# A change to a kernel

A Trainium2 kernel in Tile. Each change is traced through the code before it is run; then its result is given, and at the end why.

## The inputs

From the reference program:

~~~python
kernel_name = 'mk_seq_preln_d1_jaxref_r4_021d00'
~~~

The reference program's inputs, by name, type and shape:

~~~text
L0_attn_x: float32 [4, 2048, 256]
L0_attn_w_qkv: float32 [768, 256]
L0_attn_b_qkv: float32 [768]
L0_attn_w_o: float32 [256, 256]
L0_attn_b_o: float32 [256]
L0_ffn_w_gate: float32 [8, 256]
L0_ffn_w1: float32 [8, 256, 128]
L0_ffn_w2: float32 [8, 128, 256]
L0_ffn_w3: float32 [8, 256, 128]
L0_ffn_sw1: float32 [256, 256]
L0_ffn_sw2: float32 [256, 256]
L0_ffn_sw3: float32 [256, 256]
L0_ffn_expert_bias: float32 [8]
~~~

## The kernel

This version passes the check below.

~~~python
from contextlib import ExitStack
from collections import deque
import numpy as np
import concourse.bass as bass
import concourse.tile as tile
from concourse import mybir
F32 = mybir.dt.float32
F32R = mybir.dt.float32r
BF16 = mybir.dt.bfloat16
AF = mybir.ActivationFunctionType
ALU = mybir.AluOpType
AX = mybir.AxisListType
PSUM = bass.MemoryType.PSUM
DRAM = bass.MemoryType.DRAM
P = 128
D = 256
H = 16
C = 16
E = 8
HID = 128
QC = 512
TQ = QC // P
VW = 4 * (C + 1) + 15
EPS = 1e-5
SCALE = 1.0 / 16.0
BIG = 3e38
PACE = 0.55
CHAIN = 1
LWAIT = 1
PAT = ("S M1 X S M1 A M1 L X M1",)
def const_array(rows):
    cols, at, parts = {}, 0, []
    def put(name, a):
        nonlocal at
        a = np.broadcast_to(np.asarray(a, np.float32), (P, np.shape(a)[-1]))
        cols[name] = (at, at + a.shape[1])
        parts.append(a)
        at += a.shape[1]
    i = np.arange(P)
    put("ident", np.eye(P))
    put("ones", np.ones((P, P)))
    e = np.arange(E)
    put("tri8", (e[None, :] < e[:, None]).astype(np.float32).reshape(1, -1))
    g = np.arange(4)
    put("tri4", (g[None, :] < g[:, None]).astype(np.float32).reshape(1, -1))
    nt = rows // P
    put("rows", (2 * (np.arange(nt)[None, :, None] * P + i[:, None, None]) + np.arange(2)[None, None, :]).reshape(P, -1))
    return np.ascontiguousarray(np.concatenate(parts, 1)), cols
def pad_array(L):
    pad = np.zeros((32, L), np.float32)
    pad[15] = 1.0
    return pad
def body(tc, B, L, cols, x, wqkv, bqk, bst, bv, wo, bo, wg, w1, w2, w3, sw1, sw2, sw3, ebias, cst, pad, out):
    nc = tc.nc
    V, S, G, T = nc.vector, nc.scalar, nc.gpsimd, nc.tensor
    nchunk = B * L // QC
    NT = B * L // P
    NK = L // P
    NKC = L // QC
    NPER = L // QC
    MXS = 2 * 4 * 2 * NKC // NK
    ctx = ExitStack()
    pool = lambda name, bufs=1, space=None: ctx.enter_context(
        tc.tile_pool(name=name, bufs=bufs, **({"space": space} if space else {})))
    cp = pool("const")
    sb = pool("sb")
    ps_st = pool("ps_st", 2, PSUM)
    ps_av = pool("ps_av", 1, PSUM)
    ps_m = pool("ps_m", 3, PSUM)
    dr = pool("dr", 1, DRAM)
    r2 = lambda a: a.rearrange("p a b -> p (a b)")
    def mtile(name):
        return ps_m.tile([P, 512], F32, tag="m", name=name)
    NOSYNC = mybir.DependencyInfo(mybir.DependencyClass.NoSync, mybir.DependencyReason.DATA)
    chain = [None]
    def core(ins):
        if CHAIN and chain[0] is not None:
            tc.add_manual_dep(ins.ins, chain[0], NOSYNC, reason="order")
        chain[0] = ins.ins.name
    def rows(t, c):
        return t[c * QC:(c + 1) * QC, :].rearrange("(t p) d -> p t d", p=P)
    def xtile(name):
        return sb.tile([P, TQ, D], F32, tag="x", name=name, bufs=3)
    def f4(name, dt=F32):
        return sb.tile([P, 2, QC], dt, tag="f4", name=name, bufs=3)
    def hl(name):
        return [sb.tile([P, 2, QC], F32R, tag="hl", name=f"{name}{q}", bufs=4) for q in "hl"]
    xin = {}
    def load_x(ch):
        xin[ch] = xtile(f"x_{ch}")
        nc.sync.dma_start(xin[ch], rows(x, ch))
    load_x(0)
    cs = cp.tile([P, cst.shape[1]], F32, tag="cs", name="cs")
    nc.scalar.dma_start(cs, cst)
    K = {n: cs[:, a:b] for n, (a, b) in cols.items()}
    ident = K["ident"]
    def weight(name, src, early=False):
        n = src.shape[1]
        tmp = sb.tile([P, 2, n], F32, tag="et" if early else "sth", name=f"wt_{name}", bufs=6 if early else 2)
        (nc.scalar if early else nc.sync).dma_start(tmp, src.rearrange("(t p) n -> p t n", p=P))
        h, l = [cp.tile([P, 2, n], F32R, tag=f"{name}{q}", name=f"{name}{q}") for q in "hl"]
        S.copy(r2(h), r2(tmp))
        V.tensor_tensor(r2(l), r2(tmp), r2(h).bitcast(F32), ALU.subtract)
        return h, l
    b_qk = cp.tile([P, 4], F32, tag="b_qk", name="b_qk")
    nc.scalar.dma_start(b_qk, bqk)
    w_k = weight("w_k", wqkv[:, 256:512], True)
    w_q = weight("w_q", wqkv[:, 0:256], True)
    b_st = cp.tile([P, 6], F32, tag="b_st", name="b_st")
    nc.scalar.dma_start(b_st, bst)
    w_v = weight("w_v", wqkv[:, 512:768], True)
    def small(name, src, shape):
        t = cp.tile(shape, F32, tag=name, name=name)
        nc.scalar.dma_start(t, src)
        return t
    def mm3(o, lhs, rhs, lsl, rsl):
        k = 0
        for t in range(2):
            for a, b in ((0, 0), (0, 1), (1, 0)):
                T.matmul(o, lhs[a][:, t, lsl], rhs[b][:, t, rsl], start=k == 0, stop=k == 5)
                k += 1
    kst = [cp.tile([P, L], F32R, tag=f"kst{i}", name=f"kst{i}") for i in range(4)]
    qst = [cp.tile([P, QC], F32R, tag=f"qst{i}", name=f"qst{i}") for i in range(6)]
    kd = [dr.tile([H, 64, L], F32, tag=f"kd{i}", name=f"kd{i}") for i in range(2)]
    qd = [dr.tile([H, 64, L], F32, tag=f"qd{i}", name=f"qd{i}") for i in range(2)]
    vd = [dr.tile([P, 4, NK, VW], F32, tag=f"vd{i}", name=f"vd{i}") for i in range(2)]
    ad = [dr.tile([H, 32, L], F32, tag=f"ad{i}", name=f"ad{i}") for i in range(2)]
    resd = dr.tile([B * L, D], F32, tag="resd", name="resd")
    nhalf = cp.tile([P, TQ], F32, tag="nhalf", name="nhalf")
    V.memset(nhalf, -0.5)
    def fill_rows(t, r0, h0, h1, tok=slice(0, L)):
        src = pad[r0:r0 + 16, tok]
        nc.sync.dma_start(t[h0:h1, 48:64, tok], src.unsqueeze(0).broadcast_to([h1 - h0, 16, src.shape[1]]))
    def layernorm(X, Y, name):
        st = sb.tile([P, TQ, 6], F32, tag="bnst", name=f"st_{name}", bufs=2)
        mv = sb.tile([P, TQ, 2], F32, tag="bnmv", name=f"mv_{name}", bufs=2)
        rs = sb.tile([P, 2, TQ], F32, tag="bnrs", name=f"rs_{name}", bufs=2)
        for i in range(TQ):
            V.bn_stats(st[:, i, :], X[:, i, :])
            V.bn_aggr(mv[:, i, :], st[:, i, :])
            yield
        V.tensor_scalar(rs[:, 0, :], mv[:, :, 1], EPS, None, ALU.add)
        G.tensor_tensor(rs[:, 0, :], rs[:, 0, :], nhalf, ALU.pow)
        yield
        V.scalar_tensor_tensor(rs[:, 1, :], mv[:, :, 0], -1.0, rs[:, 0, :], ALU.mult, ALU.mult)
        yield
        for i in range(TQ):
            S.activation(Y[:, i, :], X[:, i, :], AF.Identity, scale=rs[:, 0, i:i + 1], bias=rs[:, 1, i:i + 1])
            if i % 2:
                yield
    def to_channels(src, name, keep=None, alloc=None, fast=False):
        f = keep if keep is not None or fast else f4(f"f_{name}")
        h, l = hl(f"t_{name}")
        for c in range(2):
            pt = (alloc or mtile)(f"pt_{name}{c}")
            for i in range(TQ):
                T.transpose(pt[:, i * P:(i + 1) * P], src[:, i, c * P:(c + 1) * P], ident)
            if fast:
                S.copy(h[:, c, :], pt)
                V.tensor_tensor(l[:, c, :], pt, h[:, c, :].bitcast(F32), ALU.subtract)
                if keep is not None:
                    S.copy(f[:, c, :], pt)
            else:
                S.copy(f[:, c, :], pt)
                S.copy(h[:, c, :], f[:, c, :])
                G.tensor_tensor(l[:, c, :], f[:, c, :], h[:, c, :].bitcast(F32), ALU.subtract)
            yield
        return h, l
    mark = {}
    def wait(n):
        for _ in range(n):
            yield
    xTs = {}
    def qk_proj(b, c, m, alloc=None, fast=False):
        n = f"{b}_{c}_{m}"
        xT = xTs[b, c]
        w = w_k if m >= 2 else w_q
        tok = slice(c * QC, (c + 1) * QC)
        pp = (alloc or mtile)(f"pp_{n}")
        mm3(pp, w, xT, slice((m % 2) * P, (m % 2 + 1) * P), slice(0, QC))
        hi = sb.tile([P, QC], F32R, tag="hi", name=f"hi_{n}", bufs=2)
        lo = sb.tile([P, QC], F32R, tag="lo", name=f"lo_{n}", bufs=2)
        if fast:
            S.activation(hi, pp, AF.Identity, bias=b_qk[:, m:m + 1])
            V.scalar_tensor_tensor(lo, pp, b_qk[:, m:m + 1], hi.bitcast(F32), ALU.add, ALU.subtract)
        else:
            f = sb.tile([P, QC], F32, tag="qkf", name=f"qkf_{n}", bufs=2)
            S.activation(f, pp, AF.Identity, bias=b_qk[:, m:m + 1])
            S.copy(hi, f)
            mark["G"] = G.tensor_tensor(lo, f, hi.bitcast(F32), ALU.subtract).ins
        h0 = 8 * (m % 2)
        dst = (kd if m >= 2 else qd)[b % 2]
        for r, src in enumerate((hi, hi, lo) if m >= 2 else (hi, lo, hi)):
            nc.sync.dma_start(dst[h0:h0 + 8, 16 * r:16 * r + 16, tok], src.bitcast(F32))
    def v_proj(b, c, half, alloc=None):
        n = f"{b}_{c}_{half}"
        xT = xTs[b, c]
        pv = (alloc or mtile)(f"pv_{n}")
        for j in range(2):
            i = 2 * half + j
            mm3(pv[:, j * D:(j + 1) * D], xT, w_v, slice(i * P, (i + 1) * P), slice(0, D))
        vt = sb.tile([P, 4, 2, VW], F32, tag="vt", name=f"vt_{n}", bufs=2)
        G.memset(vt, 1.0)
        for j in range(2):
            S.copy(vt[:, :, j, 0:68].rearrange("p g (h c) -> p g h c", c=17)[:, :, :, 0:16],
                   pv[:, j * D:(j + 1) * D].rearrange("p (g h c) -> p g h c", g=4, c=16))
        k0 = c * TQ + 2 * half
        nc.sync.dma_start(vd[b % 2][:, :, k0:k0 + 2, :], vt)
    xls = {}
    def norm(b, c):
        n = f"{b}_{c}"
        xls[b, c] = sb.tile([P, TQ, D], F32, tag="xn", name=f"xl_{n}", bufs=2)
        yield from layernorm(xin[b * NPER + c], xls[b, c], f"a{n}")
    def turn(b, c, alloc=None, fast=False):
        xTs[b, c] = yield from to_channels(xls[b, c], f"x{b}_{c}", alloc=alloc, fast=fast)
    def residual(b, c):
        ch = b * NPER + c
        X, xl = xin.pop(ch), xls.pop((b, c))
        for i in range(TQ):
            G.tensor_tensor(X[:, i, :], X[:, i, :], xl[:, i, :], ALU.add)
            G.tensor_tensor(X[:, i, :], X[:, i, :], b_o, ALU.add)
            yield
        nc.sync.dma_start(rows(resd, ch), X)
    def qkv(b, c):
        load_x(b * NPER + c)
        yield
        yield from norm(b, c)
        yield from turn(b, c)
        yield
        for m in (2, 3, 0, 1):
            qk_proj(b, c, m)
            yield
        for half in range(2):
            v_proj(b, c, half)
            yield
        yield from residual(b, c)
        del xTs[b, c]
    oh = cp.tile([P, NT, 2, E], BF16, tag="oh", name="oh")
    wgt = cp.tile([P, NT, 2], F32, tag="wgt", name="wgt")
    def route(ch, x2T):
        n = f"{ch}"
        r = lambda nm, shape, dt=F32: sb.tile(shape, dt, tag="r_" + nm, name=f"{nm}_{n}", bufs=1)
        lgT = mtile(f"lgT_{n}")
        for t in range(2):
            for i in range(TQ):
                T.matmul(lgT[32 * i:32 * i + 32, 0:P], w_g[:, t, :], x2T[:, t, i * P:(i + 1) * P],
                         start=t == 0, stop=t == 1, tile_position=(0, 32 * i))
        lgs = r("lgs", [P, P])
        S.copy(lgs, lgT[:, 0:P])
        yield
        lg = mtile(f"lg_{n}")
        T.transpose(lg[:, 0:P], lgs, ident)
        l3 = lg[:, 0:P].rearrange("p (t e) -> p t e", e=32)[:, :, 0:E]
        b3 = lambda a, w=E: a.unsqueeze(2).broadcast_to([P, TQ, w])
        mx = r("mx", [P, TQ])
        V.tensor_reduce(mx, l3, AX.X, ALU.max)
        sc = r("sc", [P, TQ, E])
        V.tensor_tensor(sc, l3, b3(mx), ALU.subtract)
        S.activation(sc, sc, AF.Exp)
        yield
        sm = r("sm", [P, TQ])
        V.tensor_reduce(sm, sc, AX.X, ALU.add)
        V.reciprocal(sm, sm)
        V.tensor_tensor(sc, sc, b3(sm), ALU.mult)
        sel = r("sel", [P, TQ, E])
        V.tensor_tensor(sel, sc, e_b.unsqueeze(1).broadcast_to([P, TQ, E]), ALU.add)
        gs = r("gs", [P, TQ, 4])
        s4 = sel.rearrange("p t (g k) -> p t g k", k=2)
        V.tensor_tensor(gs, s4[:, :, :, 0], s4[:, :, :, 1], ALU.add)
        yield
        def rank(val, w, tri, nm):
            gt = r("gt" + nm, [P, TQ, w, w])
            eq = r("eq" + nm, [P, TQ, w, w])
            rk = r("rk" + nm, [P, TQ, w])
            a = val.unsqueeze(2).broadcast_to([P, TQ, w, w])
            o = val.unsqueeze(3).broadcast_to([P, TQ, w, w])
            V.tensor_tensor(gt, a, o, ALU.is_gt)
            V.tensor_tensor(eq, a, o, ALU.is_equal)
            V.tensor_tensor(eq, eq, tri.rearrange("p (a b) -> p a b", a=w).unsqueeze(1).broadcast_to([P, TQ, w, w]), ALU.mult)
            yield
            V.tensor_tensor(gt, gt, eq, ALU.add)
            V.tensor_reduce(rk, gt, AX.X, ALU.add)
            return rk
        rg = yield from rank(gs, 4, K["tri4"], "4")
        kp = r("kp", [P, TQ, 4])
        V.tensor_scalar(kp, rg, 1.5, None, ALU.is_lt)
        k8 = r("k8", [P, TQ, 4, 2])
        V.tensor_tensor(k8, s4, kp.unsqueeze(3).broadcast_to([P, TQ, 4, 2]), ALU.mult)
        kn = r("kn", [P, TQ, 4])
        V.tensor_scalar(kn, kp, -1.0, BIG, ALU.add, ALU.mult)
        V.tensor_tensor(k8, k8, kn.unsqueeze(3).broadcast_to([P, TQ, 4, 2]), ALU.add)
        yield
        rk = yield from rank(k8.rearrange("p t g k -> p t (g k)"), E, K["tri8"], "8")
        yield
        tsl = slice(ch * TQ, (ch + 1) * TQ)
        tm = r("tm", [P, TQ, 2, E])
        for j in range(2):
            V.tensor_scalar(oh[:, tsl, j, :], rk, float(j), None, ALU.is_equal)
        V.tensor_tensor(tm, oh[:, tsl], sc.unsqueeze(2).broadcast_to([P, TQ, 2, E]), ALU.mult)
        V.tensor_reduce(wgt[:, tsl, :], tm, AX.X, ALU.add)
        yield
    ah = cp.tile([P, 2, HID], F32R, tag="ah", name="ah")
    al = cp.tile([P, 2, HID], F32R, tag="al", name="al")
    abT = cp.tile([P, E, 8], F32, tag="abT", name="abT")
    acc8 = cp.tile([8, D], F32, tag="acc8", name="acc8")
    x8 = cp.tile([P, 2, 8], F32, tag="x8", name="x8")
    def tables():
        with tc.issue_after(mark["G"]):
            G.memset(ah.bitcast(F32), 0.0)
            G.memset(al.bitcast(F32), 0.0)
        aT = sb.tile([P, 2, E, 8], F32, tag="aT8", name="aT8", bufs=1)
        bT = sb.tile([P, E, 8], F32, tag="bT8", name="bT8", bufs=1)
        wes = {}
        def load(e):
            wes[e] = sb.tile([P, 2, 2, HID], F32, tag="sth", name=f"we_{e}", bufs=2)
            for q in range(2):
                nc.sync.dma_start(wes[e][:, q], (w1, w3)[q][e].rearrange("(t p) n -> p t n", p=P))
        load(0)
        for e in range(E):
            if e + 1 < E:
                load(e + 1)
            yield from wait(3)
            pa = mtile(f"ta{e}")
            for q in range(2):
                for t in range(2):
                    T.matmul(pa[:, 8 * q:8 * q + 8], wes[e][:, q, t, :], x8[:, t, :], start=t == 0, stop=t == 1)
            S.copy(aT[:, 0, e, :], pa[:, 0:8])
            S.copy(bT[:, e, :], pa[:, 8:16])
        yield
        G.tensor_copy(aT[:, 1], aT[:, 0])
        G.tensor_tensor(abT, bT, aT[:, 0], ALU.mult)
        yield from wait(2)
        pt = mtile("tb")
        T.transpose(pt[:, 0:P], aT.rearrange("p d e j -> p (d e j)"), ident)
        for d in range(2):
            r0 = 64 * d
            S.copy(ah[r0:r0 + 64, d, :], pt[r0:r0 + 64, 0:P])
            V.tensor_tensor(al[r0:r0 + 64, d, :], pt[r0:r0 + 64, 0:P], ah[r0:r0 + 64, d, :].bitcast(F32), ALU.subtract)
        yield
    def moe():
        r = lambda nm, shape, dt=F32: sb.tile(shape, dt, tag="m_" + nm, name=f"m_{nm}", bufs=1)
        big = lambda nm, shape: sb.tile(shape, F32, tag="x", name=f"m_{nm}", bufs=3)
        cs_ = r("cs", [P, E])
        V.tensor_reduce(cs_, oh.rearrange("p t s e -> p e (t s)"), AX.X, ALU.add)
        pc = mtile("m_pc")
        T.matmul(pc[:, 0:E], K["ones"], cs_, start=True, stop=True)
        st = r("st", [P, 2, E + 1])
        G.memset(st, 0.0)
        V.tensor_copy(st[:, 0, 1:E + 1], pc[:, 0:E])
        cur = 0
        for d in (1, 2, 4):
            o, c = st[:, 1 - cur], st[:, cur]
            V.tensor_copy(o[:, 0:d + 1], c[:, 0:d + 1])
            V.tensor_tensor(o[:, d + 1:], c[:, d + 1:], c[:, 1:E + 1 - d], ALU.add)
            cur = 1 - cur
        cum = st[:, cur]
        NR = 2 * NT
        of = oh.rearrange("p t s e -> p (t s) e")
        wf = wgt.rearrange("p t s -> p (t s)")
        wsq = r("wsq", [P, NR])
        G.tensor_tensor(wsq, wf, wf, ALU.mult)
        oj = big("oj", [P, NR, E])
        G.tensor_tensor(oj, of, wsq.unsqueeze(2).broadcast_to([P, NR, E]), ALU.mult)
        ge = sb.tile([P, NR, E + 1], F32, tag="vst", name="m_ge", bufs=2)
        V.tensor_tensor(ge, K["rows"].unsqueeze(2).broadcast_to([P, NR, E + 1]),
                        cum.unsqueeze(1).broadcast_to([P, NR, E + 1]), ALU.is_ge)
        oe = big("oe", [P, NR, E])
        V.tensor_tensor(oe, ge[:, :, 0:E], ge[:, :, 1:E + 1], ALU.subtract)
        w_2 = [sb.tile([P, 4, D], F32, tag="x1", name=f"m_w2{h}", bufs=2) for h in range(2)]
        for h in range(2):
            nc.sync.dma_start(w_2[h], w2[4 * h:4 * h + 4].rearrange("e p n -> p e n"))
        yield
        pg = ps_av.tile([P, QC], F32, tag="av", name="pg")
        GR = 8
        NG = NR // GR
        ows, oTs, ths = {}, {}, {}
        def pick(g):
            sl = slice(g * GR, (g + 1) * GR)
            ob = sb.tile([P, GR, E, 8], BF16, tag="vt", name=f"ob_{g}", bufs=2)
            ow = ows[g] = sb.tile([P, GR, E, 8], F32, tag=("qkf", "lo")[g % 2], name=f"ow_{g}", bufs=2)
            ee = oe[:, sl, :].unsqueeze(3).broadcast_to([P, GR, E, 8])
            V.tensor_tensor(ob, ee, of[:, sl, :].unsqueeze(2).broadcast_to([P, GR, E, 8]), ALU.mult)
            G.tensor_tensor(ow, ee, oj[:, sl, :].unsqueeze(2).broadcast_to([P, GR, E, 8]), ALU.mult)
            pt = mtile(f"mo_{g}")
            obf = ob.rearrange("p r e j -> p (r e j)")
            for q in range(GR // 2):
                T.matmul(pt[:, q * P:(q + 1) * P], obf[:, q * P:(q + 1) * P], identb, start=True, stop=True)
            oT = oTs[g] = sb.tile([P, GR // 2, P], F32R, tag="hi", name=f"oT_{g}", bufs=2)
            V.tensor_copy(r2(oT), pt)
        def hidden(g):
            oT = oTs.pop(g)
            pu = ps_st.tile([P, 2, QC], F32, tag="st", name=f"mu_{g}")
            for q in range(4):
                for h, a in enumerate((ah, al)):
                    T.matmul(pu[:, q // 2, (q % 2) * 256:(q % 2 + 1) * 256], oT[:, q, :], r2(a), start=h == 0, stop=h == 1)
            th = ths[g] = sb.tile([P, GR, HID], F32, tag="et", name=f"mth_{g}", bufs=6)
            r0 = g * GR
            for q in range(4):
                S.activation(th[:, q, :], pu[:, 0, q * HID:(q + 1) * HID], AF.Sigmoid, scale=wf[:, r0 + q:r0 + q + 1])
            V.tensor_tensor(th[:, 4:8, :], pu[:, 1, :].rearrange("p (q h) -> p q h", q=4),
                            wf[:, r0 + 4:r0 + 8].unsqueeze(2).broadcast_to([P, 4, HID]), ALU.mult)
            S.activation(r2(th[:, 4:8, :]), r2(th[:, 4:8, :]), AF.Sigmoid)
        def gather(g):
            th, ow = ths.pop(g), ows.pop(g)
            for q in range(GR):
                ri = g * GR + q
                T.matmul(pg[:, 0:64], th[:, q, :], ow[:, q].rearrange("p e j -> p (e j)"),
                         start=ri == 0, stop=ri == NR - 1)
        for g in range(NG + 2):
            if g < NG:
                pick(g)
            if 1 <= g <= NG:
                hidden(g - 1)
            if g >= 2:
                gather(g - 2)
            yield
        gb = r("gb", [P, E, 8])
        V.tensor_tensor(gb, pg[:, 0:64].rearrange("p (e j) -> p e j", e=E), abT, ALU.mult)
        pr = mtile("m_pr")
        for e in range(E):
            T.matmul(pr[0:8, 0:D], gb[:, e, :], w_2[e // 4][:, e % 4, :], start=e == 0, stop=e == E - 1)
        V.tensor_tensor(acc8, pr[0:8, 0:D], acc8, ALU.add)
        nc.sync.dma_start(out[0:8, :], acc8)
        yield
    def heads_in(b, c, nh, aT, ahl, eng, lag):
        n = f"{b}_{c}"
        w = H * QC // P
        s1 = sb.tile([P, w], F32, tag="s1", name=f"s1_{n}", bufs=1)[0:nh * QC // w, :]
        tok = slice(c * QC, (c + 1) * QC)
        nc.sync.dma_start(s1, ad[b % 2][0:nh, 16, tok].rearrange("h (a n) -> h a n", n=w))
        parts = [(t, min(P, 16 * nh - P * t)) for t in range(2) if 16 * nh > P * t]
        for t, np_ in parts:
            nc.sync.dma_start(aT[0:np_, t, :], ad[b % 2][8 * t:8 * t + np_ // 16, 0:16, tok])
        yield from wait(1 + lag)
        V.reciprocal(s1, s1)
        rd = dr.tile([H * QC], F32, tag="rd", name=f"rd_{n}", bufs=2)
        nc.sync.dma_start(rd[0:nh * QC].rearrange("(p n) -> p n", n=w), s1)
        rb = f4(f"rb_{n}")
        for t, np_ in parts:
            nc.sync.dma_start(rb[0:np_, t, :], rd[8 * t * QC:(8 * t + np_ // 16) * QC].rearrange("(h q) -> h q", q=QC)
                              .unsqueeze(1).broadcast_to([np_ // 16, 16, QC]))
        yield from wait(3 + lag)
        for t, np_ in parts:
            eng.tensor_tensor(aT[0:np_, t, :], aT[0:np_, t, :], rb[0:np_, t, :], ALU.mult)
            S.copy(ahl[0][0:np_, t, :], aT[0:np_, t, :])
            eng.tensor_tensor(ahl[1][0:np_, t, :], aT[0:np_, t, :], ahl[0][0:np_, t, :].bitcast(F32), ALU.subtract)
    def post_a(b, c, ahl=None):
        ch = b * NPER + c
        n = f"{b}_{c}"
        fast = ahl is not None
        R = xtile(f"res_{n}")
        nc.sync.dma_start(R, rows(resd, ch))
        if not fast:
            ahl = hl(f"at_{n}")
            yield from heads_in(b, c, H, f4(f"aT_{n}"), ahl, G, 3 if b == B - 1 else 0)
            yield from wait(2)
        x1 = sb.tile([P, TQ, D], F32, tag="x1", name=f"x1_{n}", bufs=2)
        for half in range(2):
            po = mtile(f"po_{n}_{half}")
            for j in range(2):
                i = 2 * half + j
                mm3(po[:, j * D:(j + 1) * D], ahl, W["w_o"], slice(i * P, (i + 1) * P), slice(0, D))
            V.tensor_tensor(r2(x1[:, 2 * half:2 * half + 2, :]), po, r2(R[:, 2 * half:2 * half + 2, :]), ALU.add)
            yield
        x2 = sb.tile([P, TQ, D], F32, tag="xn", name=f"x2_{n}", bufs=2)
        yield from layernorm(x1, x2, f"b{n}")
        x2T = f4(f"x2T_{n}")
        x2hl = yield from to_channels(x2, f"x2{n}", keep=x2T, fast=fast)
        return ch, n, x1, x2T, x2hl
    last = {}
    def post_first(b, c):
        n = f"{b}_{c}l"
        last["ahl"] = hl(f"at_{n}")
        yield from heads_in(b, c, H - 4, f4(f"aT_{n}"), last["ahl"], G, 3)
    def last_heads(ao):
        pt = mtile("lh0")
        for i in range(TQ):
            T.transpose(pt[:, i * P:(i + 1) * P], ao[:, i * P:(i + 1) * P], ident)
        p4 = pt.rearrange("p (t h w) -> p t h w", t=TQ, w=32)
        rc = sb.tile([P, TQ, 4], F32, tag="rc", name="rc", bufs=1)
        at = sb.tile([P, TQ, P], F32, tag="qkf", name="lh_at", bufs=2)
        G.memset(at, 0.0)
        V.reciprocal(rc, p4[:, :, :, 16])
        V.tensor_tensor(at[:, :, 64:].rearrange("p t (h c) -> p t h c", c=16), p4[:, :, :, 0:16],
                        rc.unsqueeze(3).broadcast_to([P, TQ, 4, 16]), ALU.mult)
        pt = mtile("lh1")
        for i in range(TQ):
            T.transpose(pt[:, i * P:(i + 1) * P], at[:, i, :], ident)
        h, l = last["ahl"]
        S.copy(h[64:, 1, :], pt[64:, :])
        V.tensor_tensor(l[64:, 1, :], pt[64:, :], h[64:, 1, :].bitcast(F32), ALU.subtract)
    def post_b(ch, n, x1, x2T, x2hl, rt, eng=G):
        hT = f4(f"hT_{n}")
        hhl = hl(f"hT_{n}")
        for m in range(2):
            pa = mtile(f"pa_{n}_{m}")
            mm3(pa, W["s_1"], x2hl, slice(m * P, (m + 1) * P), slice(0, QC))
            th = sb.tile([P, QC], F32, tag="sth", name=f"th_{n}_{m}", bufs=2)
            S.activation(th, pa, AF.Tanh, scale=0.5)
            if eng is G:
                yield
            V.scalar_tensor_tensor(th, th, 1.0, pa, ALU.add, ALU.mult)
            yield
            next(rt, None)
            yield
            pb = mtile(f"pb_{n}_{m}")
            mm3(pb, W["s_3"], x2hl, slice(m * P, (m + 1) * P), slice(0, QC))
            V.scalar_tensor_tensor(hT[:, m, :], pb, 0.5, th, ALU.mult, ALU.mult)
            S.copy(hhl[0][:, m, :], hT[:, m, :])
            eng.tensor_tensor(hhl[1][:, m, :], hT[:, m, :], hhl[0][:, m, :].bitcast(F32), ALU.subtract)
            yield
            next(rt, None)
            yield
        yield
        for half in range(2):
            pd = mtile(f"pd_{n}_{half}")
            for j in range(2):
                i = 2 * half + j
                mm3(pd[:, j * D:(j + 1) * D], hhl, W["s_2"], slice(i * P, (i + 1) * P), slice(0, D))
            xv = r2(x1[:, 2 * half:2 * half + 2, :])
            V.tensor_tensor(xv, pd, xv, ALU.add)
            yield
        if ch == 0:
            S.copy(acc8, x1[0:8, 0, :])
            nc.sync.dma_start(out[8:P, :], x1[8:P, 0, :])
            nc.sync.dma_start(out[P:QC, :].rearrange("(t p) d -> p t d", p=P), x1[:, 1:, :])
        else:
            nc.sync.dma_start(rows(out, ch), x1)
    def both(a, b):
        live = [a, b]
        while live:
            for g in list(live):
                try:
                    next(g)
                except StopIteration:
                    live.remove(g)
            yield
    def post(b, c):
        end = b * NPER + c == nchunk - 1
        p = yield from post_a(b, c, last.get("ahl") if end else None)
        ch, x2T = p[0], p[3]
        rt = route(ch, x2T)
        next(rt)
        if ch == 0:
            G.tensor_copy(x8, x2T[:, :, 0:8])
            if B == 1:
                queue.append(tables())
        if not end:
            yield
            yield from post_b(*p, rt)
            yield from rt
        else:
            for _ in rt:
                pass
            yield from both(moe(), post_b(*p, iter(()), V))
    queue = deque()
    def pump(k=1):
        while k > 0 and queue:
            try:
                next(queue[0])
                k -= 1
            except StopIteration:
                queue.popleft()
    def drain(gen=None):
        while queue and (gen is None or gen in queue):
            pump()
    units = [(b, g, c) for b in range(B - 1) for g in range(4) for c in range(NPER)]
    units += [(B - 1, g, c) for h in range(2) for g in range(4) for c in range(h * NPER // 2, (h + 1) * NPER // 2)]
    fresh = [u == 0 or units[u][:2] != units[u - 1][:2] for u in range(len(units))]
    kset = np.cumsum(fresh) - 1
    vst = {}
    def kq(u, p):
        return kst[2 * int(kset[u] % 2) + p], qst[2 * (u % 3) + p]
    def load_k(u, cols):
        b, g, c = units[u]
        for p in range(2):
            h = 4 * g + 2 * p
            nc.sync.dma_start(kq(u, p)[0][:, cols].bitcast(F32), kd[b % 2][h:h + 2, :, cols].rearrange("h r n -> (h r) n"))
    def load_unit(u, keys=True):
        b, g, c = units[u]
        for p in range(2):
            h = 4 * g + 2 * p
            nc.sync.dma_start(kq(u, p)[1].bitcast(F32),
                              qd[b % 2][h:h + 2, :, c * QC:(c + 1) * QC].rearrange("h r n -> (h r) n"))
        if keys and fresh[u]:
            load_k(u, slice(0, L))
    def load_v(u):
        b, g, c = units[u]
        if fresh[u]:
            vst[kset[u]] = sb.tile([P, NK, VW], F32, tag="vst", name=f"vst_{kset[u]}", bufs=2)
            mark["D"] = nc.sync.dma_start(vst[kset[u]], vd[b % 2][:, g]).ins
    later = deque()
    qz = []
    def mx_stream():
        for u in range(len(units)):
            ms = sb.tile([P, 4, TQ, NKC], F32, tag="ms", name=f"ms_{u}", bufs=2)
            for kc in range(NKC):
                for p in range(2):
                    kt_, qt_ = kq(u, p)
                    for qt in range(TQ):
                        for j in range(2):
                            pm = mtile(f"mx_{u}_{kc}{p}{qt}{j}")
                            r0 = 64 * j
                            keys = slice(kc * QC, (kc + 1) * QC)
                            if u == 0:
                                T.matmul(pm, qz[p][:, j, qt * P:(qt + 1) * P], kt_[:, keys], start=True, stop=True)
                            else:
                                core(T.matmul(pm, qt_[r0:r0 + 63, qt * P:(qt + 1) * P], kt_[r0:r0 + 63, keys],
                                              start=True, stop=True))
                            mark["V"] = V.tensor_reduce(ms[:, 2 * p + j, qt, kc:kc + 1], pm, AX.X, ALU.max).ins
                            if (p, qt, kc, j) == (1, TQ - 1, NKC - 1, 1):
                                finish_mx(u, ms)
                            yield
    def finish_mx(u, ms):
        mm = sb.tile([P, 4 * TQ], F32, tag="mm", name=f"mm_{u}", bufs=2)
        V.tensor_reduce(mm, ms.rearrange("p h q k -> p (h q) k"), AX.X, ALU.max)
        def tr():
            pt = mtile(f"mt_{u}")
            ins = T.transpose(pt[0:4 * TQ, 0:P], mm, ident).ins
            mr = sb.tile([4 * TQ, P], F32R, tag="mr", name=f"mr_{u}", bufs=2)
            S.activation(mr, pt[0:4 * TQ, 0:P], AF.Copy, scale=-1.0)
            for p in range(2):
                qt_ = kq(u, p)[1]
                for j in range(2):
                    r0, h = 64 * j + 63, 2 * p + j
                    nc.sync.dma_start(qt_[r0:r0 + 1, :].bitcast(F32).rearrange("o (a n) -> o a n", n=P),
                                      mr[TQ * h:TQ * h + TQ, :].bitcast(F32))
            return ins
        later.append((LWAIT, tr))
    def finish_unit(u, av):
        b, g, c = units[u]
        if u == len(units) - 1:
            ao = sb.tile([P, QC], F32, tag="ao", name=f"ao_{u}", bufs=2)
            S.copy(ao, av)
            last_heads(ao)
            return
        ao = sb.tile([P, QC], F32, tag="ao", name=f"ao_{u}", bufs=2)
        S.copy(ao, av)
        nc.sync.dma_start(ad[b % 2][4 * g:4 * g + 4, :, c * QC:(c + 1) * QC].rearrange("h r n -> (h r) n"), ao)
    pair = []
    def alloc(name):
        if not pair:
            t = ps_st.tile([P, 2, QC], F32, tag="st", name=name)
            pair.extend((t[:, 1, :], t[:, 0, :]))
        return pair.pop()
    def run(gen):
        for _ in gen:
            pass
    def spread(w, name):
        t = sb.tile([P, 2, 2, 4, 64], F32R, tag="et", name=name, bufs=6)
        V.memset(t.rearrange("p q t h r -> p (q t h r)").bitcast(F32), 0.0)
        for q in range(2):
            for k in range(2):
                S.copy(t[:, q, k, :, 0:48].rearrange("p h (r i) -> p h r i", i=16),
                       w[q][:, k, 0:64].rearrange("p (h i) -> p h i", i=16).unsqueeze(2).broadcast_to([P, 4, 3, 16]))
        return [t[:, q].rearrange("p t h r -> p t (h r)") for q in range(2)]
    def stack(c, q, p, alloc, dst):
        n = f"{q}{c}{p}"
        ps = alloc(f"sk_{n}")
        mm3(ps, first[q], xTs[0, c], slice(p * P, (p + 1) * P), slice(0, QC))
        f = sb.tile([P, QC], F32, tag="qkf", name=f"sf_{n}", bufs=2)
        hi = sb.tile([P, QC], F32R, tag="hi", name=f"sh_{n}", bufs=2)
        S.activation(f, ps, AF.Identity, bias=b_st[:, 2 * q + p:2 * q + p + 1])
        S.copy(hi, f)
        V.scalar_tensor_tensor(dst, hi.bitcast(F32), b_st[:, 4 + q:5 + q], f, ALU.mult, ALU.add)
    def front(c, alloc=alloc):
        run(turn(0, c, alloc, fast=c < 2))
        for p in range(2):
            stack(c, 0, p, alloc, kst[p][:, c * QC:(c + 1) * QC])
    def proj(c, *ms):
        for m in ms:
            qk_proj(0, c, m, alloc)
    def v_pair(c):
        for half in range(2):
            v_proj(0, c, half, alloc)
    def maxima(n):
        for _ in range(n):
            next(mxs)
    load_x(1)
    load_x(2)
    for i in range(2):
        qz.append(sb.tile([P, 2, QC], F32R, tag="et", name=f"qz{i}", bufs=6))
        G.memset(r2(qz[i]).bitcast(F32), 0.0)
    mxs = mx_stream()
    first = [spread(w_k, "first_k"), spread(w_q, "first_q")]
    run(norm(0, 0))
    run(norm(0, 1))
    front(0, mtile)
    for p in range(2):
        stack(0, 1, p, alloc, qst[p])
        for j in range(2):
            r = slice(64 * j, 64 * j + 64)
            (G.tensor_copy if j else S.copy)(qz[p][r, j, :], qst[p][r, :].bitcast(F32))
    b_o = small("b_o", bo.partition_broadcast(P), [P, D])
    bvc = small("bvc", bv, [P, 2])
    wob = sb.tile([P, 2, QC], F32, tag="et", name="wob", bufs=6)
    nc.scalar.dma_start(wob[:, :, 0:D], wo.rearrange("(t p) n -> p t n", p=P))
    G.tensor_copy(wob[:, :, D:D + P], bvc.unsqueeze(2).broadcast_to([P, 2, P]))
    pb0 = mtile("bo")
    for t in range(2):
        T.matmul(pb0[:, :D], wob[:, t, D:D + P], wob[:, t, 0:D], start=t == 0, stop=t == 1)
    V.tensor_tensor(b_o, pb0[:, :D], b_o, ALU.add)
    norm2 = norm(0, 2)
    for _ in range(5):
        next(norm2)
    front(1)
    run(residual(0, 0))
    load_x(3)
    run(norm2)
    v_pair(0)
    maxima(16)
    proj(0, 0, 1, 2, 3)
    front(2)
    fill_rows(qd[0], 16, 0, 4)
    proj(1, 0)
    load_unit(1)
    v_pair(1)
    run(residual(0, 1))
    run(norm(0, 3))
    maxima(16)
    proj(1, 1, 2, 3)
    front(3)
    v_pair(2)
    run(residual(0, 2))
    maxima(16)
    v_pair(3)
    run(residual(0, 3))
    load_v(0)
    maxima(16)
    mt = later.popleft()[1]()
    with tc.issue_after(mt):
        proj(2, 0, 2)
    def rest():
        for c, m in ((3, 0), (3, 2), (2, 1), (3, 1), (2, 3), (3, 3)):
            qk_proj(0, c, m)
            yield
        for c in range(4):
            del xTs[0, c]
    def setup():
        yield
        for i in range(2):
            with tc.issue_after(mark["D"]):
                fill_rows(kd[i], 0, 0, H)
                fill_rows(qd[i], 16, 0 if i else 4, H)
            yield
        with tc.issue_after(mark["G"]):
            G.memset(w_g, 0.0)
            G.tensor_copy(identb, ident)
        nc.sync.dma_start(w_g[:, :, 0:E], wg.rearrange("(t p) n -> p t n", p=P))
        nc.sync.dma_start(e_b, ebias.partition_broadcast(P))
        for n, src in (("w_o", wo), ("s_1", sw1), ("s_3", sw3), ("s_2", sw2)):
            with tc.issue_after(mark["S"]), tc.issue_after(mark["V"]):
                W[n] = weight(n, src)
            yield
    W = {}
    w_g = cp.tile([P, 2, 32], F32, tag="w_g", name="w_g")
    e_b = cp.tile([P, E], F32, tag="e_b", name="e_b")
    identb = cp.tile([P, P], BF16, tag="identb", name="identb")
    LEAD = max(1, NK // 4)
    for _ in range(LEAD * MXS):
        next(mxs, None)
    chain[0] = None
    ready = []
    av = None
    def do_av():
        nonlocal av
        while ready:
            u, kt, es = ready.pop(0)
            if kt == 0:
                av = ps_av.tile([P, QC], F32, tag="av", name=f"av_{u}")
            b, g, c = units[u]
            for q in range(4):
                core(T.matmul(av[32 * q:32 * q + 32, :], vst[kset[u]][:, kt, 17 * q:17 * q + 32], es[q // 2][:, q % 2, :],
                              start=kt == 0, stop=kt == NK - 1, tile_position=(0, 32 * q)))
            if kt == NK - 1:
                finish_unit(u, av)
                if b == B - 1 and g == 3 and u < len(units) - 1:
                    queue.append(post(b, c))
                if u == len(units) - 2:
                    queue.append(post_first(B - 1, NPER - 1))
    nqkv = {}
    credit = [0.0]
    queue.append(rest())
    queue.append(setup())
    for u, (b, g, c) in enumerate(units):
        if u % 4 == 0:
            w = u % (4 * NPER) // 4
            if b + 1 < B and w < NPER:
                nqkv[b + 1] = qkv(b + 1, w)
                queue.append(nqkv[b + 1])
            if b and w < NPER:
                queue.append(post(b - 1, w))
            if B > 1 and b == B - 1 and w == 0:
                queue.append(tables())
        for kt in range(NK):
            es = []
            for op in PAT[kt % len(PAT)].split():
                if op == "S":
                    p = len(es)
                    kt_, qt_ = kq(u, p)
                    st = ps_st.tile([P, 2, QC], F32, tag="st", name=f"st_{u}_{kt}_{p}")
                    for j in range(2):
                        r0 = 64 * j
                        core(T.matmul(st[:, j, :], kt_[r0:r0 + 64, kt * P:(kt + 1) * P], qt_[r0:r0 + 64, :], start=True, stop=True))
                    et = sb.tile([P, 2, QC], F32, tag="et", name=f"et_{u}_{kt}_{p}", bufs=6)
                    mark["S"] = S.activation(et, st, AF.Exp, scale=SCALE).ins
                    es.append(et)
                elif op[0] == "M":
                    for _ in range(int(op[1:]) * MXS // 4):
                        next(mxs, None)
                elif op == "A":
                    do_av()
                elif op == "L":
                    for _ in range(len(later)):
                        left, run = later.popleft()
                        if left <= 0:
                            run()
                        else:
                            later.append((left - 1, run))
                elif op == "X":
                    credit[0] += 2.0 if u >= len(units) - 2 else PACE
                    while credit[0] >= 1:
                        credit[0] -= 1
                        pump(1)
            ready.append((u, kt, es))
            if kt == NK - LEAD - 1 and u + 2 < len(units):
                if units[u + 2][0] != units[u][0] and units[u + 2][0] in nqkv:
                    drain(nqkv[units[u + 2][0]])
                load_unit(u + 2)
            if kt == NK // 2 and u + 1 < len(units):
                load_v(u + 1)
    drain()
    do_av()
    while later:
        later.popleft()[1]()
    queue.append(post(B - 1, NPER - 1))
    drain()
    ctx.close()
def stack_bias(b):
    t = np.zeros((2, 2, 2, 4, 16), np.float32)
    for q, b0 in enumerate((256, 0)):
        t[q, :, :, 0:3] = b[b0:b0 + 64].reshape(2, 2, 1, 16)
    t[0, :, :, 3, 15] = 1.0
    r = np.arange(P) % 64 // 16
    return np.concatenate([t.reshape(4, P).T] + [-(r == k)[:, None].astype(np.float32) for k in (2, 1)], 1)
def _layout(inputs, B, L):
    f = lambda n: np.ascontiguousarray(inputs[n])
    cst, cols = const_array(B * L)
    a = {
        "x": f("L0_attn_x").reshape(B * L, D),
        "wqkv": f("L0_attn_w_qkv").T,
        "bqk": f("L0_attn_b_qkv")[:512].reshape(4, P).T,
        "bv": f("L0_attn_b_qkv")[512:].reshape(2, P).T,
        "wo": f("L0_attn_w_o").T,
        "bo": f("L0_attn_b_o"),
        "wg": f("L0_ffn_w_gate").T,
        "w1": f("L0_ffn_w1"),
        "w2": f("L0_ffn_w2"),
        "w3": f("L0_ffn_w3"),
        "sw1": f("L0_ffn_sw1").T,
        "sw2": f("L0_ffn_sw2").T,
        "sw3": f("L0_ffn_sw3").T,
        "ebias": f("L0_ffn_expert_bias"),
        "cst": cst,
        "pad": pad_array(L),
        "bst": stack_bias(f("L0_attn_b_qkv")),
    }
    return {k: np.ascontiguousarray(v) for k, v in a.items()}, cols
def kernel(**inputs):
    import concourse.bacc as bacc
    from concourse.bass_utils import run_bass_kernel_spmd
    inputs = {k: np.asarray(v) for k, v in inputs.items()}
    B, L, _ = inputs["L0_attn_x"].shape
    a, cols = _layout(inputs, B, L)
    nc = bacc.Bacc("TRN2", target_bir_lowering=False, num_devices=1)
    args = {n: nc.dram_tensor(n, v.shape, mybir.dt.from_np(v.dtype), kind="ExternalInput").ap() for n, v in a.items()}
    out = nc.dram_tensor("out", (B * L, D), F32, kind="ExternalOutput").ap()
    with tile.TileContext(nc) as tc:
        body(tc, B, L, cols, out=out, **args)
    r = run_bass_kernel_spmd(nc, [a], core_ids=[0])
    return r.results[0]["out"].reshape(B, L, D)
~~~

## The check

Each version is built for the chip and then run in the instruction-level simulator with its race detector on. The run must end, and the outputs must be finite and agree with the reference within bounds. A version can fail by a data race, a semaphore race, a deadlock, NaN or inf, wrong values, a read of memory that it has not written, or a refusal by the build. The simulator fills memory that was never written with NaN and refuses most reads of bytes that still belong to an earlier tile. Tile gives a tile its slot at its first write; tiles of one tag take their slots in the order in which the code first writes them, while other ready work may be reordered; a deadlock over slots is found when the kernel is built.

## Change 1, to the kernel above

~~~diff
--- before.py
+++ after.py
@@ -50,7 +50,7 @@
     pad = np.zeros((32, L), np.float32)
     pad[15] = 1.0
     return pad
-def body(tc, B, L, cols, x, wqkv, bqk, bst, bv, wo, bo, wg, w1, w2, w3, sw1, sw2, sw3, ebias, cst, pad, out):
+def body(tc, B, L, cols, x, wqkv, bqk, wst, bst, bv, wo, bo, wg, w1, w2, w3, sw1, sw2, sw3, ebias, cst, pad, out):
     nc = tc.nc
     V, S, G, T = nc.vector, nc.scalar, nc.gpsimd, nc.tensor
     nchunk = B * L // QC
@@ -74,7 +74,7 @@
     NOSYNC = mybir.DependencyInfo(mybir.DependencyClass.NoSync, mybir.DependencyReason.DATA)
     chain = [None]
     def core(ins):
-        if CHAIN and chain[0] is not None:
+        if chain[0] is not None:
             tc.add_manual_dep(ins.ins, chain[0], NOSYNC, reason="order")
         chain[0] = ins.ins.name
     def rows(t, c):
@@ -83,36 +83,43 @@
         return sb.tile([P, TQ, D], F32, tag="x", name=name, bufs=3)
     def f4(name, dt=F32):
         return sb.tile([P, 2, QC], dt, tag="f4", name=name, bufs=3)
-    def hl(name):
-        return [sb.tile([P, 2, QC], F32R, tag="hl", name=f"{name}{q}", bufs=4) for q in "hl"]
+    def hl(name, tag="hl", bufs=4):
+        return [sb.tile([P, 2, QC], F32R, tag=tag, name=f"{name}{q}", bufs=bufs) for q in "hl"]
     xin = {}
-    def load_x(ch):
-        xin[ch] = xtile(f"x_{ch}")
+    def load_x(ch, **kw):
+        xin[ch] = sb.tile([P, TQ, D], F32, name=f"x_{ch}", **(kw or dict(tag="x", bufs=3)))
         nc.sync.dma_start(xin[ch], rows(x, ch))
     load_x(0)
     cs = cp.tile([P, cst.shape[1]], F32, tag="cs", name="cs")
-    nc.scalar.dma_start(cs, cst)
     K = {n: cs[:, a:b] for n, (a, b) in cols.items()}
     ident = K["ident"]
-    def weight(name, src, early=False):
-        n = src.shape[1]
-        tmp = sb.tile([P, 2, n], F32, tag="et" if early else "sth", name=f"wt_{name}", bufs=6 if early else 2)
-        (nc.scalar if early else nc.sync).dma_start(tmp, src.rearrange("(t p) n -> p t n", p=P))
-        h, l = [cp.tile([P, 2, n], F32R, tag=f"{name}{q}", name=f"{name}{q}") for q in "hl"]
-        S.copy(r2(h), r2(tmp))
-        V.tensor_tensor(r2(l), r2(tmp), r2(h).bitcast(F32), ALU.subtract)
+    def load_w(src, tag, bufs):
+        tmp = sb.tile([P, 2, src.shape[1]], F32, tag=tag, name="wt", bufs=bufs)
+        nc.sync.dma_start(tmp, src.rearrange("(t p) n -> p t n", p=P))
+        return tmp
+    def split(name, tmp, out=None):
+        h, l = out or [cp.tile([P, 2, tmp.shape[2]], F32R, tag=f"{name}{q}", name=f"{name}{q}") for q in "hl"]
+        S.copy(h, tmp)
+        V.tensor_tensor(l, tmp, h.bitcast(F32), ALU.subtract)
         return h, l
-    b_qk = cp.tile([P, 4], F32, tag="b_qk", name="b_qk")
-    nc.scalar.dma_start(b_qk, bqk)
-    w_k = weight("w_k", wqkv[:, 256:512], True)
-    w_q = weight("w_q", wqkv[:, 0:256], True)
-    b_st = cp.tile([P, 6], F32, tag="b_st", name="b_st")
-    nc.scalar.dma_start(b_st, bst)
-    w_v = weight("w_v", wqkv[:, 512:768], True)
     def small(name, src, shape):
         t = cp.tile(shape, F32, tag=name, name=name)
-        nc.scalar.dma_start(t, src)
+        nc.sync.dma_start(t, src)
         return t
+    t_k = load_w(wst[0], "x1", 2)
+    nc.sync.dma_start(cs, cst)
+    b_st = small("b_st", bst, [P, 6])
+    t_q = load_w(wst[1], "x1", 2)
+    load_x(1)
+    t_v = load_w(wqkv[:, 512:768], "vst", 2)
+    load_x(2)
+    b_qk = small("b_qk", bqk, [P, 4])
+    b_o = small("b_o", bo.partition_broadcast(P), [P, D])
+    bvc = small("bvc", bv, [P, 2])
+    wob = sb.tile([P, 2, QC], F32, tag="et", name="wob", bufs=6)
+    nc.sync.dma_start(wob[:, :, 0:D], wo.rearrange("(t p) n -> p t n", p=P))
+    t_qk = load_w(wqkv[:, 0:512], "vst", 2)
+    load_x(3, tag="et", bufs=6)
     def mm3(o, lhs, rhs, lsl, rsl):
         k = 0
         for t in range(2):
@@ -148,9 +155,9 @@
             S.activation(Y[:, i, :], X[:, i, :], AF.Identity, scale=rs[:, 0, i:i + 1], bias=rs[:, 1, i:i + 1])
             if i % 2:
                 yield
-    def to_channels(src, name, keep=None, alloc=None, fast=False):
+    def to_channels(src, name, keep=None, alloc=None, fast=False, space=()):
         f = keep if keep is not None or fast else f4(f"f_{name}")
-        h, l = hl(f"t_{name}")
+        h, l = hl(f"t_{name}", *space)
         for c in range(2):
             pt = (alloc or mtile)(f"pt_{name}{c}")
             for i in range(TQ):
@@ -211,15 +218,19 @@
         n = f"{b}_{c}"
         xls[b, c] = sb.tile([P, TQ, D], F32, tag="xn", name=f"xl_{n}", bufs=2)
         yield from layernorm(xin[b * NPER + c], xls[b, c], f"a{n}")
-    def turn(b, c, alloc=None, fast=False):
-        xTs[b, c] = yield from to_channels(xls[b, c], f"x{b}_{c}", alloc=alloc, fast=fast)
+    def turn(b, c, alloc=None, fast=False, space=()):
+        xTs[b, c] = yield from to_channels(xls[b, c], f"x{b}_{c}", alloc=alloc, fast=fast, space=space)
     def residual(b, c):
         ch = b * NPER + c
         X, xl = xin.pop(ch), xls.pop((b, c))
         for i in range(TQ):
             G.tensor_tensor(X[:, i, :], X[:, i, :], xl[:, i, :], ALU.add)
+            if i % 2:
+                yield
+        for i in range(TQ):
             G.tensor_tensor(X[:, i, :], X[:, i, :], b_o, ALU.add)
-            yield
+            if i % 2:
+                yield
         nc.sync.dma_start(rows(resd, ch), X)
     def qkv(b, c):
         load_x(b * NPER + c)
@@ -646,15 +657,7 @@
     def run(gen):
         for _ in gen:
             pass
-    def spread(w, name):
-        t = sb.tile([P, 2, 2, 4, 64], F32R, tag="et", name=name, bufs=6)
-        V.memset(t.rearrange("p q t h r -> p (q t h r)").bitcast(F32), 0.0)
-        for q in range(2):
-            for k in range(2):
-                S.copy(t[:, q, k, :, 0:48].rearrange("p h (r i) -> p h r i", i=16),
-                       w[q][:, k, 0:64].rearrange("p (h i) -> p h i", i=16).unsqueeze(2).broadcast_to([P, 4, 3, 16]))
-        return [t[:, q].rearrange("p t h r -> p t (h r)") for q in range(2)]
-    def stack(c, q, p, alloc, dst):
+    def stack(c, q, p, dst):
         n = f"{q}{c}{p}"
         ps = alloc(f"sk_{n}")
         mm3(ps, first[q], xTs[0, c], slice(p * P, (p + 1) * P), slice(0, QC))
@@ -663,75 +666,75 @@
         S.activation(f, ps, AF.Identity, bias=b_st[:, 2 * q + p:2 * q + p + 1])
         S.copy(hi, f)
         V.scalar_tensor_tensor(dst, hi.bitcast(F32), b_st[:, 4 + q:5 + q], f, ALU.mult, ALU.add)
-    def front(c, alloc=alloc):
-        run(turn(0, c, alloc, fast=c < 2))
+    def keys(c):
         for p in range(2):
-            stack(c, 0, p, alloc, kst[p][:, c * QC:(c + 1) * QC])
-    def proj(c, *ms):
-        for m in ms:
+            stack(c, 0, p, kst[p][:, c * QC:(c + 1) * QC])
+            yield
+    def parts_of(name, tmp):
+        t = sb.tile([P, 2, 2, D], F32R, tag="et", name=name, bufs=6)
+        return split(name, tmp, (t[:, 0], t[:, 1]))
+    def proj(*cms):
+        for c, m in cms:
             qk_proj(0, c, m, alloc)
-    def v_pair(c):
+            yield
+    def values(c):
         for half in range(2):
             v_proj(0, c, half, alloc)
-    def maxima(n):
+            yield
+    def bias_o():
+        G.tensor_copy(wob[:, :, D:D + P], bvc.unsqueeze(2).broadcast_to([P, 2, P]))
+        pb0 = alloc("bo")
+        for t in range(2):
+            T.matmul(pb0[:, :D], wob[:, t, D:D + P], wob[:, t, 0:D], start=t == 0, stop=t == 1)
+        V.tensor_tensor(b_o, pb0[:, :D], b_o, ALU.add)
+        yield
+    def weave(*gens, every=1):
+        gen = (x for g in gens for x in g)
+        for k in range(16):
+            next(mxs)
+            if k % every == 0:
+                next(gen, None)
+        run(gen)
+    def steps(gen, n):
         for _ in range(n):
-            next(mxs)
-    load_x(1)
-    load_x(2)
-    for i in range(2):
-        qz.append(sb.tile([P, 2, QC], F32R, tag="et", name=f"qz{i}", bufs=6))
-        G.memset(r2(qz[i]).bitcast(F32), 0.0)
+            next(gen)
     mxs = mx_stream()
-    first = [spread(w_k, "first_k"), spread(w_q, "first_q")]
-    run(norm(0, 0))
-    run(norm(0, 1))
-    front(0, mtile)
-    for p in range(2):
-        stack(0, 1, p, alloc, qst[p])
-        for j in range(2):
-            r = slice(64 * j, 64 * j + 64)
-            (G.tensor_copy if j else S.copy)(qz[p][r, j, :], qst[p][r, :].bitcast(F32))
-    b_o = small("b_o", bo.partition_broadcast(P), [P, D])
-    bvc = small("bvc", bv, [P, 2])
-    wob = sb.tile([P, 2, QC], F32, tag="et", name="wob", bufs=6)
-    nc.scalar.dma_start(wob[:, :, 0:D], wo.rearrange("(t p) n -> p t n", p=P))
-    G.tensor_copy(wob[:, :, D:D + P], bvc.unsqueeze(2).broadcast_to([P, 2, P]))
-    pb0 = mtile("bo")
-    for t in range(2):
-        T.matmul(pb0[:, :D], wob[:, t, D:D + P], wob[:, t, 0:D], start=t == 0, stop=t == 1)
-    V.tensor_tensor(b_o, pb0[:, :D], b_o, ALU.add)
-    norm2 = norm(0, 2)
-    for _ in range(5):
-        next(norm2)
-    front(1)
-    run(residual(0, 0))
-    load_x(3)
-    run(norm2)
-    v_pair(0)
-    maxima(16)
-    proj(0, 0, 1, 2, 3)
-    front(2)
-    fill_rows(qd[0], 16, 0, 4)
-    proj(1, 0)
-    load_unit(1)
-    v_pair(1)
-    run(residual(0, 1))
-    run(norm(0, 3))
-    maxima(16)
-    proj(1, 1, 2, 3)
-    front(3)
-    v_pair(2)
-    run(residual(0, 2))
-    maxima(16)
-    v_pair(3)
-    run(residual(0, 3))
-    load_v(0)
-    maxima(16)
-    mt = later.popleft()[1]()
-    with tc.issue_after(mt):
-        proj(2, 0, 2)
+    first = [None, None]
+    W = {}
+    ENG = mybir.EngineType
+    with tc.manual_schedule(engines={ENG.PE, ENG.DVE, ENG.Activation}):
+        for i in range(2):
+            qz.append(sb.tile([P, 2, QC], F32R, tag="et", name=f"qz{i}", bufs=6))
+            G.memset(r2(qz[i]).bitcast(F32), 0.0)
+        n0, n1 = norm(0, 0), norm(0, 1)
+        steps(n0, 6)
+        first[0] = parts_of("f_k", t_k)
+        run(n0)
+        steps(n1, 4)
+        run(turn(0, 0, mtile, fast=True))
+        steps(n1, 1)
+        run(keys(0))
+        first[1] = parts_of("f_q", t_q)
+        run(n1)
+        for p in range(2):
+            stack(0, 1, p, qst[p])
+            for j in range(2):
+                r = slice(64 * j, 64 * j + 64)
+                (G.tensor_copy if j else S.copy)(qz[p][r, j, :], qst[p][r, :].bitcast(F32))
+        w_v = split("w_v", t_v)
+        weave(turn(0, 1, alloc, fast=True), keys(1), values(0), bias_o(), residual(0, 0), norm(0, 2))
+        w_q = split("w_q", t_qk[:, :, 0:D])
+        w_k = split("w_k", t_qk[:, :, D:2 * D])
+        weave(turn(0, 2, alloc, space=("x1", 2)), keys(2), values(1), proj((1, 0)), residual(0, 1), norm(0, 3))
+        fill_rows(qd[0], 16, 0, 4)
+        load_unit(1)
+        weave(turn(0, 3, alloc, space=("f4", 3)), keys(3), values(2), proj((0, 0), (0, 2)), residual(0, 2))
+        weave(values(3), proj((1, 2), (2, 0), (2, 2)), residual(0, 3))
+        load_v(0)
+        mt = later.popleft()[1]()
+        run(proj((3, 0), (3, 2)))
     def rest():
-        for c, m in ((3, 0), (3, 2), (2, 1), (3, 1), (2, 3), (3, 3)):
+        for c, m in [(c, m) for m in (1, 3) for c in range(4)]:
             qk_proj(0, c, m)
             yield
         for c in range(4):
@@ -750,9 +753,8 @@
         nc.sync.dma_start(e_b, ebias.partition_broadcast(P))
         for n, src in (("w_o", wo), ("s_1", sw1), ("s_3", sw3), ("s_2", sw2)):
             with tc.issue_after(mark["S"]), tc.issue_after(mark["V"]):
-                W[n] = weight(n, src)
-            yield
-    W = {}
+                W[n] = split(n, load_w(src, "sth", 2))
+            yield
     w_g = cp.tile([P, 2, 32], F32, tag="w_g", name="w_g")
     e_b = cp.tile([P, E], F32, tag="e_b", name="e_b")
     identb = cp.tile([P, P], BF16, tag="identb", name="identb")
@@ -843,12 +845,18 @@
     t[0, :, :, 3, 15] = 1.0
     r = np.arange(P) % 64 // 16
     return np.concatenate([t.reshape(4, P).T] + [-(r == k)[:, None].astype(np.float32) for k in (2, 1)], 1)
+def stack_weights(w):
+    t = np.zeros((2, 4, 4, 16, D), np.float32)
+    for q, b0 in enumerate((256, 0)):
+        t[q, :, 0:3] = w[b0:b0 + 64].reshape(4, 1, 16, D)
+    return t.reshape(2, D, D).transpose(0, 2, 1)
 def _layout(inputs, B, L):
     f = lambda n: np.ascontiguousarray(inputs[n])
     cst, cols = const_array(B * L)
     a = {
         "x": f("L0_attn_x").reshape(B * L, D),
         "wqkv": f("L0_attn_w_qkv").T,
+        "wst": stack_weights(f("L0_attn_w_qkv")),
         "bqk": f("L0_attn_b_qkv")[:512].reshape(4, P).T,
         "bv": f("L0_attn_b_qkv")[512:].reshape(2, P).T,
         "wo": f("L0_attn_w_o").T,
~~~

### Trace

**1. Hunks.**
- `body` takes `wst`; `core` drops `CHAIN` (it is 1).
- `hl` takes tag and bufs; `load_x` takes a tag; `weight` becomes `load_w` plus `split`.
- Early loads all move to `nc.sync`: `t_k`, `t_q` (tag x1, 2 slots), `t_v`, `t_qk` (vst, 2), `wob` and `x_3` (et, 6).
- `to_channels` and `turn` take `space`.
- `residual` becomes two loops.
- `spread` is removed; `keys`, `parts_of`, `values`, `bias_o`, `weave`, `steps` are added, and `proj` is rewritten.
- The prologue is rewritten under `tc.manual_schedule` for PE, DVE and ACT.
- `rest` does m in (1, 3) for all four c.
- `setup` uses `split(load_w)`; the host gains `stack_weights`.

**2. Constants.** The prologue loads four chunks of batch 0 and calls `maxima(16)` four times. One `kc` gives 2·4·2 = 16 yields, so NKC = NPER = 4, L = 2048, NK = 16, MXS = 4, LEAD = 4.

**3. `stack_weights`.** `t[q, head, r, i, d]` reshaped to (2, 256, 256) and transposed gives `wst[q][d, 64h+16r+i]`, with r = 3 zero. `spread` built columns `(h r)` of 64 with three copies of 16 and 16 zeros, so the layout is identical. q = 0 takes b0 = 256, the keys, as in `stack_bias`. `parts_of` returns `t[:,0]`, `t[:,1]`, each [P,2,256], which `mm3` indexes as `lhs[a][:, t, lsl]`. `w_q` takes columns 0:256 of `t_qk` and `w_k` takes 256:512, as before.

**4. Names.** `v_proj` first runs in weave 1, after `w_v = split(...)`. `qk_proj` first runs in weave 2, after `w_q` and `w_k` are bound. `steps(n0, 6)` is within the 8 yields of `layernorm`, and n1 takes 4+1. `run` is rebound only later, in the main loop. `xls[0,1]` exists from the first `next(n1)`. `bias_o` precedes `residual(0,0)` in weave 1, so `b_o` is folded before its first use.

**5. Does the max stream read keys before they are written?** Weave k runs kc = k−1. Weave 1 reads `kst[p][:, 0:512]`, written by `run(keys(0))`, and `qz`, filled just before. `keys(1)`, `keys(2)`, `keys(3)` are traced in weaves 1 to 3 and read in weaves 2 to 4. The 64th step calls `finish_mx`, so `later` holds `tr` at `later.popleft()`.

**6. Q reads from `qd[0]`.** `load_unit(1)` reads heads 0:4, tokens 512:1024. `proj((1,0))` in weave 2 wrote rows 0:48, and `fill_rows(qd[0], 16, 0, 4)` wrote rows 48:64. Unit 2 loads at u=0, kt=11 and needs (2,0), from weave 4. Unit 3 needs (3,0), from the last `run(proj(...))`. Unit 4 is g=1, c=0. It needs (0,0) and m=2 for all c, written in weaves 3 and 4 and the last `proj`, all in the prologue. Units 1 to 3 are not fresh, so no keys are loaded for them. `load_v(0)` follows `values(0..3)`.

**7. Is m=1 or 3 read before `rest` writes it?** Heads 8 and up are first loaded for unit 8, at u=6. The pump gives 2·0.55·16 ≈ 17 steps per unit. `rest` takes 8, so it ends near kt=7 of u=0. `setup` then traces the first `fill_rows` near kt=9 and the router weights by kt=11, long before unit 4 loads at u=2. `mark["G"]` is set by the non-fast `qk_proj`, and `mark["D"]` by `load_v(0)`.

**8. Tag et, 6 slots.** First writes: `wob`, `x_3`, `qz0`, `qz1`, `f_k`, `f_q`, exactly six. No other et tile is written in the prologue, since the weight staging has left this tag. `wob` frees after `bias_o`, `f_q` after the Q stacks, `f_k` after `keys(3)`, `x_3` after `residual(0,3)`, and `qz` after the 64th max. All free before `et_0_0_0`. Sizes are at most 4096 bytes, the same as [P,2,512] fp32.

**9. Tags holding xT.** All four `xTs[0,c]` now live until `rest`. c=0 and c=1 fill the 4 hl slots.
- c=2 takes both x1 slots. `t_k` and `t_q` were read by `parts_of` earlier in program order. Its `f` takes one f4 slot, freed after the Pool subtracts.
- c=3 writes `f`, `h`, `l` into f4: three tiles in three slots. One of them needs the slot of `f_x0_2`, whose readers were traced in weave 2 and do not depend on c=3.

The next users are `qkv(1,0)` (hl, f4) or `post`, both queued behind `rest` and `setup`. Their first writes follow the last reads of these tiles in trace order, so no cycle forms.

**10. Tags vst, x, xn.** `t_v` and `t_qk` fill vst and are split before weaves 1 and 2; `vst_0` comes after weave 4. `x_0..x_2` fill tag x. With `x_3` in et, the sync queue has no load that waits on a residual. `xl_0_2` needs the slot of `xl_0_0`, freed by the Pool adds of `residual(0,0)`, which is traced just before `norm(0,2)`. Those adds read only `x_0` and `xl_0_0`; the `b_o` adds wait on a DVE op traced earlier. `xl_0_3` follows `residual(0,1)` in the same way. Every slot wait points backward in program order, so holding PE, DVE and ACT in order cannot close a loop.

**11. PSUM pairs.** `alloc` hands out bank 0, then bank 1, of an st tile.
- Before weave 1: `keys(0)` 2, Q stacks 2.
- Weave 1: turn 2, keys 2, values 2, `bias_o` 1, total 7.
- Weave 2: 2+2+2+1 = 7.
- Weave 3: 2+2+2+2 = 8.
- Weave 4: 2+3 = 5.
- Last `proj`: 2.

The total is 33, so one half stays unused. The old prologue left halves paired, but an unwritten half is never read. `rest` passes no `alloc` and uses `mtile`. The odd half from `bias_o` is written by `turn(0,2)` while its tile is still live, since its release follows all accessors. With 2 slots, a new tile waits only on readers traced earlier. Each half is a full 2 KiB bank. The Trainium skill, in PSUM — Partial Sum Buffer, says a first matmul clears bits only in its own bank, so the halves do not disturb each other. `pb0` writes columns 0:256 with `start` on t=0 and only `pb0[:, :D]` is read.

**12. Operands and removed blocks.** `split` now passes 3-D views, and strided ones for `t_qk`; dim 0 is still the partition step. The DMAs are fp32 to fp32 with no cast. Removing `issue_after(mt)` drops only an ordering hint, and data waits come from tile access tracking. `kst` columns are written by DVE while PE reads other columns in SBUF; the ranges are disjoint. `residual` keeps the per-slice order, xl then `b_o`.

**13. Space.** `t_v` is 2 KiB and `t_qk` 4 KiB per partition, under vst's 16·83·4 = 5312 bytes. The x1 and f4 tiles stay 4096 bytes. No tag grows.

**14. Weighing.** No printed line shows an unwritten read, a wrong index or a slot cycle. `tc.manual_schedule` is new, and the Trainium skill does not say what it checks; that is the remaining uncertainty, as a refusal or a build deadlock. The riskiest new access is `turn(0, 3, alloc, space=("f4", 3))` filling all f4 slots with hl and x1 also full. It is closed by `queue.append(rest())` standing first in the queue. The version is expected to pass.

Verdict before the run: it passes the check (chance of passing: 70 in 100).

### Result

The version passed the check.

## Why change 1 passed

A near version deadlocked:

~~~text
DeadlockException: Deadlock detected!
Tile wt_1465 (needed by I-1466, InstDMACopy from kernel.py::98) is waiting for a slot of tag 'sth' of pool 'sb' (bufs=2); all of that tag's slots are held by wt_1396, wt_1428.
Tile vt_0_2_0_650 (needed by I-651, InstMemset from kernel.py::210) is waiting for a slot of tag 'vt' of pool 'sb' (bufs=2); all of that tag's slots are held by vt_0_1_0_479, vt_0_1_1_500.
Tile t_x0_2h_415 (needed by I-422, InstTensorCopy from kernel.py::172) is waiting for a slot of tag 'hl' of pool 'sb' (bufs=4); all of that tag's slots are held by t_x0_0h_168, t_x0_0l_169, t_x0_1h_252, t_x0_1l_253.
[cut]
~~~

From that version to this one:

~~~diff
--- before.py
+++ after.py
@@ -84,6 +84,6 @@
     def f4(name, dt=F32):
         return sb.tile([P, 2, QC], dt, tag="f4", name=name, bufs=3)
-    def hl(name):
-        return [sb.tile([P, 2, QC], F32R, tag="hl", name=f"{name}{q}", bufs=4) for q in "hl"]
+    def hl(name, tag="hl", bufs=4):
+        return [sb.tile([P, 2, QC], F32R, tag=tag, name=f"{name}{q}", bufs=bufs) for q in "hl"]
     xin = {}
     def load_x(ch, **kw):
@@ -156,7 +156,7 @@
             if i % 2:
                 yield
-    def to_channels(src, name, keep=None, alloc=None, fast=False):
+    def to_channels(src, name, keep=None, alloc=None, fast=False, space=()):
         f = keep if keep is not None or fast else f4(f"f_{name}")
-        h, l = hl(f"t_{name}")
+        h, l = hl(f"t_{name}", *space)
         for c in range(2):
             pt = (alloc or mtile)(f"pt_{name}{c}")
@@ -219,6 +219,6 @@
         xls[b, c] = sb.tile([P, TQ, D], F32, tag="xn", name=f"xl_{n}", bufs=2)
         yield from layernorm(xin[b * NPER + c], xls[b, c], f"a{n}")
-    def turn(b, c, alloc=None, fast=False):
-        xTs[b, c] = yield from to_channels(xls[b, c], f"x{b}_{c}", alloc=alloc, fast=fast)
+    def turn(b, c, alloc=None, fast=False, space=()):
+        xTs[b, c] = yield from to_channels(xls[b, c], f"x{b}_{c}", alloc=alloc, fast=fast, space=space)
     def residual(b, c):
         ch = b * NPER + c
@@ -726,8 +726,8 @@
         w_q = split("w_q", t_qk[:, :, 0:D])
         w_k = split("w_k", t_qk[:, :, D:2 * D])
-        weave(turn(0, 2, alloc), keys(2), values(1), proj((1, 0)), residual(0, 1), norm(0, 3))
+        weave(turn(0, 2, alloc, space=("x1", 2)), keys(2), values(1), proj((1, 0)), residual(0, 1), norm(0, 3))
         fill_rows(qd[0], 16, 0, 4)
         load_unit(1)
-        weave(turn(0, 3, alloc), keys(3), values(2), proj((0, 0), (0, 2)), residual(0, 2))
+        weave(turn(0, 3, alloc, space=("f4", 3)), keys(3), values(2), proj((0, 0), (0, 2)), residual(0, 2))
         weave(values(3), proj((1, 2), (2, 0), (2, 2)), residual(0, 3))
         load_v(0)
~~~

The change most easily breaks on the lifetime of `xTs[0, c]`. The new order postpones m = 1 and 3 for all four chunks to `rest`, so all four hi/lo pairs, eight tiles, are live until after the prologue. Tag `hl` has `bufs=4`.

In the near version every `turn` draws from `hl`. The message shows `t_x0_2h_415` waiting while `t_x0_0h_168`, `t_x0_0l_169`, `t_x0_1h_252` and `t_x0_1l_253` hold all four slots. Chunk 0's pair is still read by `proj((0, 0), (0, 2))` and by `rest`, both traced after `keys(2)`. Those matmuls cannot run first, because tiles of one tag are first written in code order. `proj((0, 0), (0, 2))` writes `st` tiles that come after the one `keys(2)` first writes, and `rest` writes `m` tiles that come after the maxima reading the columns from `keys(2)`. `keys(2)` needs the waiting tile. The `vt` and `sth` waits likely follow from this; the message is cut.

The rule comes from the message and the code: a slot wait must not point at readers queued behind it. The old prologue finished `proj(0, 0, 1, 2, 3)` before `front(2)`.

The lines that keep it right are `space=("x1", 2)` and `space=("f4", 3)`. The x1 slots are free once `parts_of` has split `t_k` and `t_q`. Chunk 3's `f`, `h`, `l` fill three f4 slots, one of them only after `f_x0_2` is read in weave 2. The near deadlock was found at build, so no program existed.

The trace in hindsight. Step 9 decided it: it counted chunks 0 and 1 filling the four `hl` slots and placed chunks 2 and 3 in x1 and f4, the lines the near version lacks.

Step 11 holds. `front(0, mtile)` used `mtile`, so the old `alloc` calls number 2 + 12 + 8 + 8 + 2 = 32, which is even. The new total of 33 is right.

The unit numbers in steps 6 and 7 assume B > 1, which the printed shape of `L0_attn_x` gives (B = 4); the pump counts at u = 0 do not depend on B, since `rest` and `setup` stand first in the queue. Step 10 assumed `tc.manual_schedule` keeps program order, and step 14 left open a refusal or a build deadlock. The pass settles that the builder accepts it and finds no slot cycle; the chip is not run.

To carry over. When a reorder postpones the last reader of a tile, count the tiles of that tag live at once against `bufs`, and check that each tile needing a freed slot is written after the holder's last reader in trace order.
